# A change to a kernel

A Trainium2 kernel in raw Bass. Each change is traced through the code before it is run; then its result is given, and at the end why.

## The inputs

The reference program's inputs, by name, type and shape:

~~~text
L0_attn_x: float32 [8, 256, 128]
L0_attn_wq: float32 [1024, 128]
L0_attn_w_kv_down: float32 [64, 128]
L0_attn_w_k_up: float32 [1024, 64]
L0_attn_w_v_up: float32 [1024, 64]
L0_attn_wo: float32 [128, 1024]
L0_ffn_gate_w: float32 [128, 8]
L0_ffn_gate_b: float32 [8]
L0_ffn_w1: float32 [8, 128, 512]
L0_ffn_b1: float32 [8, 512]
L0_ffn_w2: float32 [8, 512, 128]
L0_ffn_b2: float32 [8, 128]
~~~

## The kernel

This version passes the check below. Parts that the changes do not touch are left out, as marked.

~~~python
from contextlib import ExitStack
import numpy as np
import concourse.bass as bass
from concourse import mybir
F32 = mybir.dt.float32
F32R = mybir.dt.float32r
BF16 = mybir.dt.bfloat16
I32 = mybir.dt.int32
U32 = mybir.dt.uint32
ALU = mybir.AluOpType
ACT = mybir.ActivationFunctionType
X_AXIS = mybir.AxisListType.X
P = 128
B, S, C = 8, 256, 128
NT = B * S // P
H, HD = 16, 64
HALF = HD // 2
LAT = 64
NG = 4
HPG = H // NG
NP = H // 2
NI = 2 * NG
E, FF = 8, 512
FB = FF // P
TOP_K = 2
NR = NT + E - 2
FW = FF + FB
LN_EPS = 1e-5
NEG = -1e30
SW = P + S
NQ = 4
TQ = NT // NQ
QW = TQ * P
DW = LAT + E
LEAD = 5
G_LEAD = LEAD * NP
TURNS = ((0, 2), (2, 4), (4, 8), (8, 12), (12, 16))
W_PARTS = NG
TWO_J = 20
COUNT_SLOT = 18
SCATTER_SLOT = 22
GATHER_SLOT = G_LEAD + 3
GATHER_ORDER = (10, 11, 0, 1, 2, 3, 12, 13, 4, 5, 6, 7, 8, 9, 14, 15)
FINALS = {48: 0, 50: 5, 52: 1, 54: 2, 56: 3, 58: 6, 60: 4}
FINAL_ORDER = tuple(FINALS.values()) + (7,)
Z_PART = 18
def host_constants():
    f = np.float32
    inv = (f(1.0) / f(10000.0) ** (np.arange(0, HD, 2, dtype=f) / f(HD))).astype(f)
    ang = np.arange(S, dtype=f)[None, :] * np.tile(inv, HPG)[:, None]
# ... lines 51 to 63 left out
def wait(eng, s, v):
    if not isinstance(v, int) or v > 0:
        eng.wait_ge(s, v)
def build(nc, x, wqT, w_dgT, w_kupT, w_vup, woT, gate_b, w1, b1, w2, b2,
          c_rot, c_ident, c_mask, c_before, c_expert, c_excl, c_incl, c_tile, out):
    with ExitStack() as ctx:
        def sb(name, shape, dt=F32):
            return ctx.enter_context(nc.sbuf_tensor(name, shape, dt))
        def sem(name):
            return ctx.enter_context(nc.semaphore(name))
        bank = [ctx.enter_context(nc.psum_tensor(f"bank{i}", [P, 512], F32)) for i in range(8)]
        s_bank, t_bank, j_bank, w_bank, o_bank, y_bank = bank[0:2], bank[2:4], bank[4], bank[5], bank[6], bank[7]
        sorted_x = nc.dram_tensor("sorted_x", [NR * P, C], F32).ap()
        sorted_g = nc.dram_tensor("sorted_g", [NR * P, C], F32).ap()
        ident = sb("ident", [P, P])
        eye2 = sb("eye2", [P, LAT], F32R)
        mask = sb("mask", [P, SW])
        x_sb = sb("x_sb", [P, NT, C])
# ... lines 82 to 106 left out
        pexp = sb("pexp", [P, 2, 2, SW])
        probs = sb("probs", [P, 2, 2, SW])
        probsT = sb("probsT", [P, 2, 2, SW])
        ctxT = sb("ctxT", [P, NP, S])
        y_keep = sb("y_keep", [P, LEAD, 2 * C])
        gated = sb("gated", [P, 2 * C])
        res = sb("res", [P, 2 * C])
        wdg = sb("wdg", [C, DW])
        wdg_h = sb("wdg_h", [C, DW], F32R)
        wdg_l = sb("wdg_l", [C, DW], F32R)
        z = sb("z", [P, NR, C])
        wv_sb = z[:, 0:4, :].rearrange("p n c -> p (n c)").rearrange("p (n l) -> p n l", l=LAT)
        wo_sb = z[:, 4:12, :]
# ... lines 120 to 151 left out
        wkup = w1_sb[:, H * HD:2 * H * HD]
# ... lines 153 to 155 left out
        NC_IN = 5
# ... lines 157 to 159 left out
        wk_in = [sem(f"wk_in{i}") for i in range(2)]
# ... lines 161 to 165 left out
        m_in = sem("m_in")
# ... lines 167 to 184 left out
        vo_done = sem("vo_done")
# ... lines 186 to 196 left out
        tile_ready = sem("tile_ready")
# ... lines 198 to 209 left out
        probsT_ready = sem("probsT_ready")
        pv_done = sem("pv_done")
        ctx_ready = sem("ctx_ready")
        y_step = sem("y_step")
        y_read = sem("y_read")
        res_ready = sem("res_ready")
        out_done = sem("out_done")
        xs_in = sem("xs_in")
        xsT_done = sem("xsT_done")
        xsT_ready = sem("xsT_ready")
        h_done = sem("h_done")
        hid_ready = sem("hid_ready")
        w1_ready = sem("w1_ready")
# ... lines 223 to 228 left out
        w_part = [slice(i * S, (i + 1) * S) for i in range(W_PARTS)]
        def program(start, slot, finish, experts):
            start()
            for g in range(B * NP):
                if g == G_LEAD:
                    finish(LEAD - 1)
                    experts()
                slot(g)
            finish(B - 1)
        def scaler(g, i, k):
            busy = SCATTER_SLOT <= g - 1 < SCATTER_SLOT + NT or GATHER_SLOT <= g - 1 < GATHER_SLOT + NT
            return "pool" if k or not busy else ("vector", "scalar")[i]
        def take_turns(eng, g, i, k):
            if g and scaler(g - 1, i, k) != scaler(g, i, k):
                eng.wait_ge(probs_ready[i][k], g)
        def turned_to(u):
            t0, t1 = TURNS[u]
            return (bank[0], o_bank, w_bank, w_bank, w_bank)[u][:, 0:(t1 - t0) * P]
        def latents_to(u):
            t0, t1 = TURNS[u]
            return (bank[1], bank[0], w_bank, w_bank, w_bank)[u][0:DW, 0:(t1 - t0) * P]
        def tokens(u):
            return slice(TURNS[u][0] * P, TURNS[u][1] * P)
        def logits_at(u):
            return slice(0, QW) if u > 1 else tokens(u)
        def over_tiles(eng, step):
            step(-1, 1)
            step(0, 0)
            step(1, 1)
            with eng.Fori(1, NR // 2 - 1) as m:
                step(2 * m, 0)
                step(2 * m + 1, 1)
            step(NR - 2, 0)
            step(NR - 1, 1)
        def experts_of(engine, first, count):
            return nc.values_load_multi_w_load_instructions(
                tile_e[0:1, bass.ds(first, count)], engines=[engine], min_val=0, max_val=E - 1)[1]
        def has(t, lead):
            return not isinstance(t, int) or 0 <= t + lead < NR
        def bank_of(m):
            return bank[4 + m % 2] if m < NI or m - NI >= TWO_J else j_bank
        half_rows = [slice(HD * i, HD * i + HD) for i in range(2)]
        block = ctx.enter_context(nc.Block())
        def place_halves(eng, n, halves):
            for half in halves:
                for pair in range(2):
                    eng.dma_start(qk_sb[half::2, :, 2 * (n % NG) + pair, :],
                                  staged[HD * pair:HD * pair + HD, n % 2, half]).then_inc(qk_in[n % NG], 16)
        @block.sync
        def _(sp):
            def place(n, halves=(0, 1)):
                sp.wait_ge(staged_ready, 2 * n + 2)
                wait(sp, scores_done, 2 * n + 2 - NP)
                place_halves(sp, n, halves)
            def start():
                xv = x.rearrange("b (n p) c -> p (b n) c", p=P)
                def rows_in(u):
                    n = slice(*TURNS[u])
                    sp.dma_start(x_sb[:, n, :], xv[:, n, :]).then_inc(x_in[u], 16)
                rows_in(0)
                sp.dma_start(wq_in[:, 0:S], wqT[:, 0:S]).then_inc(wq_in_done[0], 16)
                sp.dma_start(rot[:], c_rot).then_inc(rot_in, 16)
                rows_in(1)
                sp.dma_start(wq_in[:, S:], wqT[:, S:]).then_inc(wq_in_done[1], 16)
                sp.dma_start(wv_sb, w_vup).then_inc(w_in, 16)
                sp.dma_start(wo_sb, woT).then_inc(w_in, 16)
                sp.dma_start(mask[:, 0:P], c_mask).then_inc(m_in, 16)
                sp.dma_start(mask[:, 2 * P:3 * P], c_mask).then_inc(m_in, 16)
                sp.dma_start(gb[:], gate_b.rearrange("(a e) -> a e", a=1).broadcast_to([P, E])).then_inc(gb_in, 16)
                rows_in(2)
                place(0, (0,))
                place(1)
                rows_in(3)
                place(2)
                rows_in(4)
                place(3)
                for dst, src in ((cex[:], c_expert), (cexcl[:], c_excl), (cincl[:], c_incl),
                                 (cbef, c_before), (ctile[:], c_tile[0:1])):
                    sp.dma_start(dst, src).then_inc(c_in, 16)
            def expert_weights(k):
                if k == 0:
                    sp.wait_ge(wq_low, W_PARTS)
                    sp.wait_ge(wk_low, W_PARTS)
                    w1_view = w1_sb[:].rearrange("p (e f) -> p e f", e=E)
                    sp.dma_start(w1_view[:, :, 0:FF], w1.rearrange("e c f -> c e f")).then_inc(f_in, 16)
                    sp.dma_start(w1_view[:, :, FF:FW], b1).then_inc(f_in, 16)
                elif k == 1:
                    for i in range(FB):
                        sp.dma_start(w2_sb[:, i], w2.rearrange("e (k p) c -> k p e c", p=P)[i]).then_inc(f_in, 16)
                else:
                    sp.dma_start(b2_all[:], b2.rearrange("e c -> (e c)").rearrange("(a n) -> a n", a=1)
                                 .broadcast_to([P, E * C])).then_inc(fb_in, 16)
                    sp.wait_ge(zero_ready, 1)
                    sp.dma_start(sorted_x.rearrange("(j p) c -> p j c", p=P),
                                 zeros.unsqueeze(1).broadcast_to([P, NR, C])).then_inc(zero_out, 16)
            def store(k):
                b = FINAL_ORDER[k]
                sp.wait_ge(res_ready, k + 1)
                sp.dma_start(out[b].rearrange("(n p) c -> p n c", p=P),
                             res[:].rearrange("p (n c) -> p n c", c=C)).then_inc(out_done, 16)
            def load(first, last):
                sp.dma_start(z[:, first:last, :],
                             sorted_x.rearrange("(j p) c -> p j c", p=P)[:, first:last, :]).then_inc(xs_in, 16)
            def slot(g):
                if g in FINALS:
                    store(FINAL_ORDER.index(FINALS[g]))
                if g == G_LEAD - 1:
                    sp.wait_ge(scattered, 16 * NT)
                    load(0, 4)
                    sp.wait_ge(xs_in, 16)
                    load(4, NR)
                if g % 2 and g + NI < B * NP:
                    place((g + NI) // 2)
                if g in (1, 3, 5):
                    expert_weights(g // 2)
            def finish(b):
                if b == B - 1:
                    store(B - 1)
            def experts():
                for q, n in enumerate((slice(0, Z_PART), slice(Z_PART, NR))):
                    sp.wait_ge(g_ready, q + 1)
                    sp.dma_start(sorted_g.rearrange("(j p) c -> p j c", p=P)[:, n, :], z[:, n, :]).then_inc(g_out, 16)
            program(start, slot, finish, experts)
            sp.wait_ge(out_done, 16 * B)
        @block.gpsimd
        def _(pool):
            def rotated(m):
                n = m // 2
                pool.wait_ge(rope_done, m + 1)
                if n >= 2:
                    pool.wait_ge(qk_in[(n - 2) % NG], 64 * ((n - 2) // NG + 1))
                pool.tensor_tensor(staged[:, n % 2, :, m % 2, :], rot_out[:, m % 2, :, 0:S], rot_out[:, m % 2, :, S:2 * S],
                                   op=ALU.add).then_inc(staged_ready, 1)
            def scale(g):
                for i in range(2):
                    for k, c in enumerate(rows):
                        if scaler(g, i, k) == "pool":
                            take_turns(pool, g, i, k)
                            pool.wait_ge(rden_ready, g + 1)
                            wait(pool, probsT_done, 2 * g - 3 + i)
                            pool.tensor_scalar(probs[:, g % 2, i, c], pexp[:, g % 2, i, c], rden[:, g % 2, i, k:k + 1],
                                               1.0, ALU.mult, ALU.mult).then_inc(probs_ready[i][k], 1)
            def scatter(n):
                if n == 0:
                    pool.wait_ge(zero_out, 16)
                    pool.wait_ge(pos_ready, 1)
                pool.indirect_dma_start(
                    out=sorted_x, out_offset=bass.IndirectOffsetOnAxis(ap=pos[:, n:n + 1], axis=0),
                    in_=xn[:, n, :], in_offset=None).then_inc(scattered, 16)
            def gather(n):
                pool.wait_ge(scattered, 16 * NT)
                pool.wait_ge(g_out, 32)
                pool.indirect_dma_start(
                    out=gate[:, n, :], out_offset=None, in_=sorted_g,
                    in_offset=bass.IndirectOffsetOnAxis(ap=pos[:, n:n + 1], axis=0)).then_inc(g_in[n // 2], 16)
            def rstd(u):
                n = slice(*TURNS[u])
                pool.wait_ge(var_ready, u + 1)
                pool.tensor_tensor(rstd_all[:, n], veps[:, n], halfneg[:, n], op=ALU.pow).then_inc(rstd_ready, 1)
            def key_low(i):
                c = w_part[i]
                pool.wait_ge(wk_high, i + 1)
                pool.tensor_tensor(wk_l[:, c], wkup[:, c], wk_h[:, c].bitcast(F32), op=ALU.subtract).then_inc(wk_low, 1)
            def start():
                pool.memset(halfneg[:], -0.5)
                pool.memset(zeros, 0.0).then_inc(zero_ready, 1)
                pool.memset(mask[:, P:2 * P], 0.0).then_inc(zero_ready, 1)
                pool.wait_ge(zero_ready, 2)
                rstd(0)
                key_low(0)
                rstd(1)
                key_low(1)
                key_low(2)
                rotated(0)
                rotated(1)
                key_low(3)
                for m in range(2, 7):
                    rotated(m)
                scale(0)
                rotated(7)
            def slot(g):
                if g + 1 < B * NP and g != G_LEAD:
                    scale(g + 1)
                if SCATTER_SLOT <= g < SCATTER_SLOT + NT:
                    scatter(g - SCATTER_SLOT)
                if GATHER_SLOT <= g < GATHER_SLOT + NT:
                    gather(GATHER_ORDER[g - GATHER_SLOT])
                if g + NI < B * NP:
                    rotated(g + NI)
                if g in (1, 5, 9):
                    rstd(2 + g // 4)
            def finish(b):
                if b == LEAD - 1:
                    scale(G_LEAD + 1)
            def experts():
                ids = [None] * 2
                def own_weights(t, i):
                    wait(pool, h_done, t - 1)
                    wait(pool, hid_ready, t - 1)
                    pool.tensor_copy(w1_own[:, i, :], w1_sb[:, bass.ds(ids[i] * FW, FW)]).then_inc(w1_ready, 1)
                def step(t, i):
                    if has(t, 2):
                        if i == 0:
                            ids[:] = experts_of(mybir.EngineType.Pool, t + 2, 2)
                        own_weights(t + 2, i)
                pool.wait_ge(tile_ready, 1)
                pool.wait_ge(f_in, 16 * (2 + FB))
                ids[:] = experts_of(mybir.EngineType.Pool, 0, 2)
                own_weights(0, 0)
                own_weights(1, 1)
                step(0, 0)
                step(1, 1)
                with pool.Fori(1, NR // 2 - 1) as m:
                    step(2 * m, 0)
                    step(2 * m + 1, 1)
            program(start, slot, finish, experts)
        @block.vector
        def _(dve):
            step = [0]
            def then(ins):
                step[0] += 1
                ins.then_inc(dve_step, 1)
                dve.wait_ge(dve_step, step[0])
            def rotate(m):
                dve.wait_ge(proj_done, m + 1)
                wait(dve, staged_ready, m - 1)
                dve.tensor_tensor(rot_out[:, m % 2], bank_of(m)[:].unsqueeze(1).broadcast_to([P, 2, 2 * S]), rot[:],
                                  op=ALU.mult).then_inc(rope_done, 1)
            def row_max(g):
                dve.wait_ge(scores_done, g + 1)
                wait(dve, exp_done, 2 * g - 2)
                for i in range(2):
                    for k, c in enumerate(rows):
                        t = dve.tensor_tensor_reduce(masked[:, g % 2, i, c], s_bank[i][:, c], mask[:, c], -1.0, -NEG * 1e8,
                                                     ALU.add, ALU.min, negmax[:, g % 2, i, k:k + 1])
                    t.then_inc(masked_ready, 1)
            def denominators(g):
                dve.wait_ge(exp_done, 2 * g + 2)
                dve.reciprocal(rden[:, g % 2].rearrange("p i k -> p (i k)"),
                               rowsum[:, g % 2].rearrange("p i k -> p (i k)")).then_inc(rden_ready, 1)
            def scale(g):
                for i in range(2):
                    for k, c in enumerate(rows):
                        if scaler(g, i, k) == "vector":
                            take_turns(dve, g, i, k)
                            dve.wait_ge(rden_ready, g + 1)
                            wait(dve, probsT_done, 2 * g - 3 + i)
                            dve.tensor_scalar(probs[:, g % 2, i, c], pexp[:, g % 2, i, c], rden[:, g % 2, i, k:k + 1],
                                              None, ALU.mult).then_inc(probs_ready[i][k], 1)
            def stats(u, first=0, last=TQ):
                tiles = range(*TURNS[u])[first:last]
                dve.wait_ge(x_in[u], 16)
                for n in tiles:
                    m = dve.bn_stats(st6[:, n, :], x_sb[:, n, :])
                then(m)
                for n in tiles:
                    m = dve.bn_aggr(mv[:, n, :], st6[:, n, :])
                then(m)
            def variances(u):
                n = slice(*TURNS[u])
                dve.tensor_scalar(veps[:, n], mv[:, n, 1], LN_EPS, None, ALU.add).then_inc(var_ready, 1)
            def normalise(u):
                dve.wait_ge(rstd_ready, u + 1)
                for n in range(*TURNS[u]):
                    dve.tensor_scalar(xn[:, n, :], x_sb[:, n, :], mv[:, n, 0:1], rstd_all[:, n:n + 1],
                                      ALU.subtract, ALU.mult).then_inc(xn_ready, 1)
            def turned_low(u):
                dve.wait_ge(xT_high, u + 1)
                c = tokens(u)
                dve.tensor_tensor(xnT_l[:, c], turned_to(u), xnT_h[:, c].bitcast(F32), op=ALU.subtract).then_inc(xT_low, 1)
            def latents_low(u):
                dve.wait_ge(latT_high, u + 1)
                c = tokens(u)
                dve.tensor_tensor(latT[LAT:P, c], latents_to(u)[0:LAT, :], latT[0:LAT, c].bitcast(F32),
                                  op=ALU.subtract).then_inc(latT_low, 1)
# ... lines 504 to 511 left out
            def best(q):
                dve.wait_ge(lg_ready, q + 1)
                for k in range(q * TQ, (q + 1) * TQ):
                    last = dve.max(top[:, k, :], lg[:, k, :])
                then(last)
            def best_at(q):
                for k in range(q * TQ, (q + 1) * TQ):
                    last = dve.max_index(topi[:, k, :], top[:, k, :], lg[:, k, :])
                then(last)
# ... lines 521 to 539 left out
            def places():
                then(dve.tensor_tensor(rank[:], rank[:], hot[:], op=ALU.mult))
                then(dve.tensor_reduce(place_f[:], rank[:], X_AXIS, ALU.add))
                dve.tensor_copy(pos[:], place_f[:]).then_inc(pos_ready, 1)
            def tile_experts():
                then(dve.tensor_tensor(cmp[:], cum[0:1, 1, :].unsqueeze(1).broadcast_to([1, NR, E]), ctile[:], op=ALU.is_le))
                then(dve.tensor_reduce(tef[:], cmp[:], X_AXIS, ALU.add))
                dve.tensor_scalar(tile_e[:], tef[:], float(E - 1), None, ALU.min).then_inc(tile_ready, 1)
            def weight_low(s_high, v, lo, hi, whole, k, s_low):
                dve.wait_ge(s_high, v)
                dve.scalar_tensor_tensor(out=lo, in0=whole, scalar=k, in1=hi.bitcast(F32), op0=ALU.mult,
                                         op1=ALU.subtract).then_inc(s_low, 1)
            def query_low(i):
                c = w_part[i]
                weight_low(wq_high, i + 1, wq_l[:, c], wq_h[:, c], wq_in[:, c], HD ** -0.5, wq_low)
            def start():
                dve.memset(ones16[:], 1.0).then_inc(hot_ready, 1)
                stats(0)
                variances(0)
                weight_low(wd_high, 1, wdg_l[:], wdg_h[:], wdg[:], 1.0, wd_low)
                stats(1)
                variances(1)
                normalise(0)
                query_low(0)
                turned_low(0)
                latents_low(0)
                dve.wait_ge(rot_in, 16)
                rotate(0)
                rotate(1)
                normalise(1)
                query_low(1)
                turned_low(1)
                rotate(2)
                query_low(2)
                latents_low(1)
                rotate(3)
                query_low(3)
                rotate(4)
                rotate(5)
                dve.wait_ge(m_in, 32)
                dve.wait_ge(zero_ready, 2)
                row_max(0)
                rotate(6)
                row_max(1)
                denominators(0)
                rotate(7)
                logits(0)
            def take_y(b):
                dve.wait_ge(y_step, NP * b + NP)
                dve.tensor_copy(y_keep[:, b, :], y_bank[:, 0:2 * C]).then_inc(y_read, 1)
            def finalise(b):
                k = FINAL_ORDER.index(b)
                dve.wait_ge(g_in[b], 32)
                g2 = gate[:, 2 * b:2 * b + 2, :].rearrange("p n c -> p (n c)")
                if b >= LEAD:
                    dve.wait_ge(y_step, NP * b + NP)
                    m = dve.tensor_tensor(gated[:], y_bank[:, 0:2 * C], g2, op=ALU.mult)
                    m.then_inc(y_read, 1)
                    dve.wait_ge(y_read, b + 1)
                else:
                    then(dve.tensor_tensor(gated[:], y_keep[:, b, :], g2, op=ALU.mult))
                wait(dve, out_done, 16 * k)
                dve.tensor_tensor(res[:], gated[:], x_sb[:, 2 * b:2 * b + 2, :].rearrange("p n c -> p (n c)"),
                                  op=ALU.add).then_inc(res_ready, 1)
            def slot(g):
                if g % NP == 2 and 0 < g // NP < LEAD:
                    take_y(g // NP - 1)
                if g in FINALS and FINALS[g] >= LEAD:
                    finalise(FINALS[g])
# ... lines 609 to 613 left out
                    logits(g // 4)
                if g + 2 < B * NP:
                    row_max(g + 2)
                if g + 1 < B * NP and g != G_LEAD:
                    denominators(g + 1)
                    scale(g + 1)
                if g + NI < B * NP:
                    rotate(g + NI)
                if g == 0:
                    stats(2, 0, 2)
                if g == 1:
                    stats(2, 2, 4)
                    variances(2)
                if g == 2:
# ... lines 628 to 661 left out
                if g == COUNT_SLOT + 3:
                    places()
                if g == COUNT_SLOT + 4:
                    tile_experts()
                if g in FINALS and FINALS[g] < LEAD:
                    finalise(FINALS[g])
            def finish(b):
                if b == B - 1:
                    finalise(b)
                else:
                    denominators(G_LEAD + 1)
                    scale(G_LEAD + 1)
            def experts():
                def turned_rows(t, i):
                    dve.wait_ge(xsT_done, t + 1)
                    wait(dve, h_done, t - 1)
                    dve.tensor_copy(xsT[:, i, :], bank[i][:, 0:P]).then_inc(xsT_ready, 1)
                ids = [None] * 2
                dve.wait_ge(tile_ready, 1)
                dve.wait_ge(fb_in, 16)
                def step_of(t, i):
                    if has(t, 2):
                        turned_rows(t + 2, i)
                    if has(t, 0) and i == 0:
                        ids[:] = experts_of(mybir.EngineType.DVE, t, 2)
                    if has(t, 0):
                        dve.wait_ge(e_done, t + 1)
                        dve.tensor_tensor(z[:, bass.ds(t, 1), :].rearrange("p a c -> p (a c)"), bank[6 + i][:, 0:C],
                                          b2_all[:, bass.ds(ids[i] * C, C)], op=ALU.add).then_inc(z_ready, 1)
                turned_rows(0, 0)
                take_y(LEAD - 1)
                over_tiles(dve, step_of)
            program(start, slot, finish, experts)
        @block.scalar
        def _(act):
            def exponentials(g, i):
                act.wait_ge(masked_ready, 2 * g + i + 1)
                for k, c in enumerate(rows):
                    wait(act, probs_ready[i][k], g - 1)
                    e = act.activation(pexp[:, g % 2, i, c], masked[:, g % 2, i, c], ACT.Exp,
                                       bias=negmax[:, g % 2, i, k:k + 1], scale=-1.0,
                                       accum_out=rowsum[:, g % 2, i, k:k + 1])
                e.then_inc(exp_done, 1)
            def scale(g):
                for i in range(2):
                    for k, c in enumerate(rows):
                        if scaler(g, i, k) == "scalar":
                            take_turns(act, g, i, k)
                            act.wait_ge(rden_ready, g + 1)
                            wait(act, probsT_done, 2 * g - 3 + i)
                            act.mul(probs[:, g % 2, i, c], pexp[:, g % 2, i, c],
                                    rden[:, g % 2, i, k:k + 1]).then_inc(probs_ready[i][k], 1)
            def turned_probs(g):
                wait(act, pv_done, g - 1)
                for i in range(2):
                    act.wait_ge(probsT_done, 2 * g + i + 1)
                    act.copy(probsT[:, g % 2, i, :], t_bank[i][:, 0:SW]).then_inc(probsT_ready, 1)
            def ctx_out(g):
                act.wait_ge(pv_done, g + 1)
                wait(act, y_step, g + 1 - NP)
                act.copy(ctxT[:, g % NP, :], o_bank[:, 0:S]).then_inc(ctx_ready, 1)
            def turned(u):
                act.wait_ge(xT_done, u + 1)
                act.copy(xnT_h[:, tokens(u)], turned_to(u)).then_inc(xT_high, 1)
            def latents_high(u):
                act.wait_ge(latT_done, u + 1)
                act.copy(latT[0:LAT, tokens(u)], latents_to(u)[0:LAT, :]).then_inc(latT_high, 1)
            def logits_out(u):
                act.wait_ge(latT_done, u + 1)
                wait(act, lat_turned, u - 1)
                act.copy(lgT[LAT:DW, logits_at(u)], latents_to(u)[LAT:DW, :]).then_inc(lgT_ready, 1)
            def latents_copied(q):
                src = y_bank if q == 0 else w_bank
                act.wait_ge(lat_turned, q + 1)
                act.copy(lat_all[:, q * TQ:(q + 1) * TQ, :].rearrange("p n l -> p (n l)"),
                         src[:, 0:TQ * LAT]).then_inc(lat_copied, 1)
            def query_high(i):
                c = w_part[i]
                act.wait_ge(wq_in_done[min(i, 1)], 16)
                act.mul(wq_h[:, c], wq_in[:, c], HD ** -0.5).then_inc(wq_high, 1)
            def key_high(i):
                c = w_part[i]
                act.wait_ge(wk_in[min(i, 1)], 16)
                act.copy(wk_h[:, c], wkup[:, c]).then_inc(wk_high, 1)
            def start():
                act.dma_start(wdg[:], w_dgT).then_inc(wd_in, 16)
                act.dma_start(ident[:], c_ident).then_inc(id_in, 16)
                act.dma_start(wkup[:, 0:S], w_kupT[:, 0:S]).then_inc(wk_in[0], 16)
                act.dma_start(wkup[:, S:], w_kupT[:, S:]).then_inc(wk_in[1], 16)
                act.wait_ge(wd_in, 16)
                act.copy(wdg_h[:], wdg[:]).then_inc(wd_high, 1)
                query_high(0)
                key_high(0)
                act.wait_ge(id_in, 16)
                act.copy(eye2[0:LAT, :], ident[0:LAT, 0:LAT])
                act.copy(eye2[LAT:P, :], ident[LAT:P, LAT:P]).then_inc(eye_ready, 1)
                turned(0)
                latents_high(0)
                query_high(1)
                key_high(1)
                query_high(2)
                key_high(2)
                act.wait_ge(staged_ready, 2)
                place_halves(act, 0, (1,))
                turned(1)
                query_high(3)
                key_high(3)
                latents_high(1)
                logits_out(0)
                logits_out(1)
                act.wait_ge(vo_done, 1)
                for i in range(2):
                    act.copy(vo_sb[:, 4 * i:4 * i + 4, :].rearrange("p n c -> p (n c)"), bank[2 + i][:]).then_inc(vo_ready, 1)
                latents_copied(0)
                exponentials(0, 0)
                exponentials(0, 1)
            def slot(g):
                if g in (4, 8, 12):
                    turned(g // 4 + 1)
                if g in (5, 9, 13):
                    latents_high(g // 4 + 1)
                if g in (7, 11, 15):
                    latents_copied(g // 4)
                if g == COUNT_SLOT + 1:
                    act.wait_ge(cnt_done, 1)
                    act.copy(counts[:], w_bank[:, 0:(NT + 1) * E]).then_inc(cnt_read, 1)
                more = g + 1 < B * NP and g != G_LEAD
                if more:
                    exponentials(g + 1, 0)
                if g > 1 and g not in (G_LEAD, G_LEAD + 1):
                    ctx_out(g - 2)
                if more:
                    exponentials(g + 1, 1)
                turned_probs(g)
                if more:
                    scale(g + 1)
                if g in (5, 9, 13):
                    logits_out(g // 4 + 1)
            def finish(b):
                g = NP * b + NP
                ctx_out(g - 2)
                if g == G_LEAD:
                    exponentials(g + 1, 0)
                ctx_out(g - 1)
                if g == G_LEAD:
                    exponentials(g + 1, 1)
                    scale(g + 1)
            def experts():
                def step(t, i):
                    if has(t, 1):
                        act.wait_ge(h_done, t + 2)
                        wait(act, e_done, t)
                        o = 1 - i
                        for k in range(FB):
                            a = act.activation(hidT[:, o, k, :], bank[4 + o][:, k * P:(k + 1) * P], ACT.Gelu,
                                               bias=w1_own[:, o, FF + k:FF + k + 1])
                        a.then_inc(hid_ready, 1)
                over_tiles(act, step)
                for n in (slice(0, Z_PART), slice(Z_PART, NR)):
                    act.wait_ge(z_ready, n.stop)
                    act.activation(z[:, n, :], z[:, n, :], ACT.Silu, scale=float(TOP_K)).then_inc(g_ready, 1)
            program(start, slot, finish, experts)
        @block.tensor
        def _(pe):
# ... lines 826 to 830 left out
            def project(m):
                b, n, g = m // NI, m % NI, m - NI
                wait(pe, rope_done, m if 0 <= g <= TWO_J else m - 1)
                if g == TWO_J + 1:
                    pe.wait_ge(cnt_read, 1)
                for half in range(2):
                    c = slice((2 * (n // 2) + half) * P, (2 * (n // 2) + half + 1) * P)
                    o, t = bank_of(m)[:, half * S:(half + 1) * S], slice(b * S, (b + 1) * S)
                    if n % 2 == 0:
                        last = split_matmul(o, (wq_h[:, c], wq_l[:, c]), (xnT_h[:, t], xnT_l[:, t]))
                    else:
                        pe.matmul(o, wk_h[:, c], latT[:, t], start=True, stop=False)
                        last = pe.matmul(o, wk_l[:, c], latT[:, t], start=False, stop=True)
                last.then_inc(proj_done, 1)
            def scores(g):
                p = g % NP
                if p % 2 == 0:
                    pe.wait_ge(qk_in[p // 2], 64 * (g // NP) + 64)
                wait(pe, masked_ready, 2 * g)
                for i, r in enumerate(half_rows):
                    pe.matmul(s_bank[i][:, P:SW], qk_sb[r, 0, p, P:S], qk_sb[r, 1, p, :], start=True, stop=True)
                for i, r in enumerate(half_rows):
                    m = pe.matmul(s_bank[i][:, 0:P], qk_sb[r, 0, p, 0:P], qk_sb[r, 1, p, 0:P], start=True, stop=True)
                m.then_inc(scores_done, 1)
            def turn(g):
                for i in range(2):
                    wait(pe, probsT_ready, 2 * g + i - 1)
                    for k in range(3):
                        if k < 2:
                            pe.wait_ge(probs_ready[i][k], g + 1)
                        t = pe.transpose(t_bank[i][:, k * P:(k + 1) * P], probs[:, g % 2, i, k * P:(k + 1) * P], ident[:])
                    t.then_inc(probsT_done, 1)
            def values(g):
                b = g // NP
                if g == G_LEAD:
                    pe.wait_ge(z_ready, NR)
                wait(pe, ctx_ready, g)
                pe.wait_ge(probsT_ready, 2 * g + 2)
                for i, r in enumerate(half_rows):
                    pe.matmul(o_bank[r, 0:S], lat_all[:, 2 * b, :], probsT[:, g % 2, i, 0:S], start=True, stop=False)
                for i, r in enumerate(half_rows):
                    m = pe.matmul(o_bank[r, P:S], lat_all[:, 2 * b + 1, :], probsT[:, g % 2, i, S:SW], start=False, stop=True)
                m.then_inc(pv_done, 1)
            def output(g):
                b, p = g // NP, g % NP
                if p == 0:
                    wait(pe, y_read, b)
                if g == 0:
                    pe.wait_ge(lg_ready, 1)
                pe.wait_ge(ctx_ready, g + 1)
                for i in range(2):
                    m = pe.matmul(y_bank[:, i * C:(i + 1) * C], ctxT[:, p, i * P:(i + 1) * P], vo_sb[:, p, :],
                                  start=(p == 0 and i == 0), stop=(p == NP - 1), skip_group_check=True)
                m.then_inc(y_step, 1)
            def turn_rows(u):
                if u == 2:
                    pe.wait_ge(rope_done, NI)
                elif u > 2:
                    pe.wait_ge(lat_copied, u - 1)
                    pe.wait_ge(lg_ready, u - 1)
                for k, n in enumerate(range(*TURNS[u])):
                    pe.wait_ge(xn_ready, n + 1)
                    t = pe.transpose(turned_to(u)[:, k * P:(k + 1) * P], xn[:, n, :], ident[:])
                t.then_inc(xT_done, 1)
            def latents(u):
                if u == 0:
                    pe.wait_ge(wd_low, 1)
                pe.wait_ge(xT_low, u + 1)
                c = tokens(u)
                split_matmul(latents_to(u), (wdg_h[:], wdg_l[:]), (xnT_h[:, c], xnT_l[:, c])).then_inc(latT_done, 1)
            def turn_latents(q):
                pe.wait_ge(latT_low, q + 2)
                pe.wait_ge(lgT_ready, q + 2)
                if q == 0:
                    pe.wait_ge(eye_ready, 1)
                o = y_bank if q == 0 else w_bank
                for n in range(TQ):
                    k = (TQ * q + n) * P
                    pe.matmul(o[:, n * LAT:(n + 1) * LAT], latT[:, k:k + P], eye2[:], start=True, stop=True)
                for n in range(TQ):
                    m = pe.transpose(o[:, TQ * LAT + n * E:TQ * LAT + (n + 1) * E], lgT[LAT:DW, n * P:(n + 1) * P],
                                     ident[LAT:DW, LAT:DW])
                m.then_inc(lat_turned, 1)
# ... lines 914 to 921 left out
                              hot16[:, n:n + 1, :].broadcast_to([P, NT - 1 - n, E]),
                              start=False, stop=(n == NT - 2), skip_group_check=True)
                for n in range(NT):
                    m = pe.matmul(w_bank[:, NT * E:(NT + 1) * E], ones16[:], hot16[:, n, :], start=False, stop=(n == NT - 1),
                                  skip_group_check=True)
                m.then_inc(cnt_done, 1)
            def value_output_weights():
                pe.wait_ge(w_in, 32)
                for h in range(H):
                    r = slice(HD * (h % 2), HD * (h % 2) + HD)
                    m = pe.matmul(bank[2 + h // 8][r, (h // 2 % 4) * C:(h // 2 % 4 + 1) * C], wv_sb[r, h // 2, :],
                                  wo_sb[r, h // 2, :], start=True, stop=True)
                m.then_inc(vo_done, 1)
            def start():
                pe.wait_ge(id_in, 16)
                turn_rows(0)
                latents(0)
                pe.wait_ge(wq_low, 1)
                project(0)
                pe.wait_ge(wk_low, 1)
                pe.wait_ge(latT_low, 1)
                project(1)
                turn_rows(1)
                pe.wait_ge(wq_low, 2)
                project(2)
                latents(1)
                pe.wait_ge(wk_low, 2)
                project(3)
                value_output_weights()
                pe.wait_ge(wq_low, 3)
                project(4)
                turn_latents(0)
                pe.wait_ge(wk_low, 3)
                project(5)
                scores(0)
                pe.wait_ge(wq_low, 4)
                project(6)
                scores(1)
                pe.wait_ge(wk_low, 4)
                project(7)
                pe.wait_ge(vo_ready, 2)
                pe.wait_ge(lat_copied, 1)
            def slot(g):
                if g + 2 < B * NP:
                    scores(g + 2)
                if g + NI < B * NP:
                    project(g + NI)
                turn(g)
                if g in (3, 7, 11):
                    turn_rows(g // 4 + 2)
                if g in (4, 8, 12):
                    latents(g // 4 + 1)
                if g in (6, 10, 14):
                    turn_latents(g // 4)
                if g == COUNT_SLOT:
                    count_tokens()
                if g > 1 and g not in (G_LEAD, G_LEAD + 1):
                    output(g - 2)
                if g > 0 and g != G_LEAD:
                    values(g - 1)
            def turn_tile(t, i):
                wait(pe, xsT_ready, t - 1)
                pe.transpose(bank[i][:, 0:P], z[:, t, :], ident[:]).then_inc(xsT_done, 1)
            def finish(b):
                g = NP * b + NP
                output(g - 2)
                values(g - 1)
                if g == G_LEAD:
                    pe.wait_ge(masked_ready, 2 * G_LEAD + 4)
                    pe.wait_ge(xs_in, 16)
                    turn_tile(0, 0)
                output(g - 1)
            def experts():
                pe.wait_ge(tile_ready, 1)
                pe.wait_ge(f_in, 16 * (2 + FB))
                pe.wait_ge(rope_done, NI * (LEAD + 1))
                ids = [None] * 2
                def step(t, i):
                    o = 1 - i
                    if has(t, 1):
                        pe.wait_ge(xsT_ready, t + 2)
                        pe.wait_ge(w1_ready, t + 2)
                        wait(pe, hid_ready, t)
                        for k in range(FB):
                            m = pe.matmul(bank[4 + o][:, k * P:(k + 1) * P], w1_own[:, o, k * P:(k + 1) * P], xsT[:, o, :],
                                          start=True, stop=True)
                        m.then_inc(h_done, 1)
                    if has(t, 2):
                        turn_tile(t + 2, i)
                    if has(t, 0) and i == 0:
                        ids[:] = experts_of(mybir.EngineType.PE, t, 2)
                    if has(t, 0):
                        e = ids[i]
                        pe.wait_ge(hid_ready, t + 1)
                        if t == 1:
                            pe.wait_ge(xs_in, 32)
                            pe.wait_ge(y_read, LEAD)
                        wait(pe, z_ready, t - 1)
                        for k in range(FB):
                            m = pe.matmul(bank[6 + i][:, 0:C], hidT[:, i, k, :],
                                          w2_sb[:, k, :, :].rearrange("p e c -> p (e c)")[:, bass.ds(e * C, C)],
                                          start=(k == 0), stop=(k == FB - 1))
                        m.then_inc(e_done, 1)
                for t in range(-1, NR):
                    step(t, t % 2)
            program(start, slot, finish, experts)
def kernel(**inputs):
# ... lines 1029 to 1032 left out
    arrays = {
# ... lines 1034 to 1036 left out
        "w_kupT": np.tile(by_half(g["L0_attn_w_k_up"]), (2, 1)),
# ... lines 1038 to 1048 left out
    aps = {k: nc.dram_tensor(f"in_{k}", v.shape, mybir.dt.from_np(v.dtype), kind="ExternalInput").ap()
           for k, v in arrays.items()}
    out = nc.dram_tensor("out", (B, S, C), F32, kind="ExternalOutput").ap()
# ... lines 1052 to 1055 left out
~~~

## The check

Each version is built for the chip and then run in the instruction-level simulator with its race detector on. The run must end, and the outputs must be finite and agree with the reference within bounds. A version can fail by a data race, a semaphore race, a deadlock, NaN or inf, wrong values, a read of memory that it has not written, or a refusal by the build. The simulator fills memory that was never written with NaN and refuses most reads of bytes that still belong to an earlier tile.

## Change 1, to the kernel above

~~~diff
--- before.py
+++ after.py
@@ -110,7 +110,7 @@
         ctxT = sb("ctxT", [P, NP, S])
         y_keep = sb("y_keep", [P, LEAD, 2 * C])
         gated = sb("gated", [P, 2 * C])
-        res = sb("res", [P, 2 * C])
+        res = sb("res", [P, 2, 2 * C])
         wdg = sb("wdg", [C, DW])
         wdg_h = sb("wdg_h", [C, DW], F32R)
         wdg_l = sb("wdg_l", [C, DW], F32R)
@@ -237,6 +237,8 @@
             finish(B - 1)
         def scaler(g, i, k):
             busy = SCATTER_SLOT <= g - 1 < SCATTER_SLOT + NT or GATHER_SLOT <= g - 1 < GATHER_SLOT + NT
+            if g >= B * NP - 3:
+                return ("vector", "pool")[i]
             return "pool" if k or not busy else ("vector", "scalar")[i]
         def take_turns(eng, g, i, k):
             if g and scaler(g - 1, i, k) != scaler(g, i, k):
@@ -287,13 +289,14 @@
                     sp.dma_start(x_sb[:, n, :], xv[:, n, :]).then_inc(x_in[u], 16)
                 rows_in(0)
                 sp.dma_start(wq_in[:, 0:S], wqT[:, 0:S]).then_inc(wq_in_done[0], 16)
+                rows_in(1)
                 sp.dma_start(rot[:], c_rot).then_inc(rot_in, 16)
-                rows_in(1)
                 sp.dma_start(wq_in[:, S:], wqT[:, S:]).then_inc(wq_in_done[1], 16)
+                sp.dma_start(wkup[:, S:], w_kupT[:, S:]).then_inc(wk_in[1], 16)
+                sp.dma_start(mask[:, 0:P], c_mask).then_inc(m_in, 16)
+                sp.dma_start(mask[:, 2 * P:3 * P], c_mask).then_inc(m_in, 16)
                 sp.dma_start(wv_sb, w_vup).then_inc(w_in, 16)
                 sp.dma_start(wo_sb, woT).then_inc(w_in, 16)
-                sp.dma_start(mask[:, 0:P], c_mask).then_inc(m_in, 16)
-                sp.dma_start(mask[:, 2 * P:3 * P], c_mask).then_inc(m_in, 16)
                 sp.dma_start(gb[:], gate_b.rearrange("(a e) -> a e", a=1).broadcast_to([P, E])).then_inc(gb_in, 16)
                 rows_in(2)
                 place(0, (0,))
@@ -325,7 +328,7 @@
                 b = FINAL_ORDER[k]
                 sp.wait_ge(res_ready, k + 1)
                 sp.dma_start(out[b].rearrange("(n p) c -> p n c", p=P),
-                             res[:].rearrange("p (n c) -> p n c", c=C)).then_inc(out_done, 16)
+                             res[:, k % 2].rearrange("p (n c) -> p n c", c=C)).then_inc(out_done, 16)
             def load(first, last):
                 sp.dma_start(z[:, first:last, :],
                              sorted_x.rearrange("(j p) c -> p j c", p=P)[:, first:last, :]).then_inc(xs_in, 16)
@@ -409,17 +412,14 @@
             def slot(g):
                 if g + 1 < B * NP and g != G_LEAD:
                     scale(g + 1)
+                if g + NI < B * NP:
+                    rotated(g + NI)
                 if SCATTER_SLOT <= g < SCATTER_SLOT + NT:
                     scatter(g - SCATTER_SLOT)
                 if GATHER_SLOT <= g < GATHER_SLOT + NT:
                     gather(GATHER_ORDER[g - GATHER_SLOT])
-                if g + NI < B * NP:
-                    rotated(g + NI)
                 if g in (1, 5, 9):
                     rstd(2 + g // 4)
-            def finish(b):
-                if b == LEAD - 1:
-                    scale(G_LEAD + 1)
             def experts():
                 ids = [None] * 2
                 def own_weights(t, i):
@@ -436,12 +436,13 @@
                 ids[:] = experts_of(mybir.EngineType.Pool, 0, 2)
                 own_weights(0, 0)
                 own_weights(1, 1)
+                scale(G_LEAD + 1)
                 step(0, 0)
                 step(1, 1)
                 with pool.Fori(1, NR // 2 - 1) as m:
                     step(2 * m, 0)
                     step(2 * m + 1, 1)
-            program(start, slot, finish, experts)
+            program(start, slot, lambda b: None, experts)
         @block.vector
         def _(dve):
             step = [0]
@@ -557,20 +558,20 @@
                 stats(0)
                 variances(0)
                 weight_low(wd_high, 1, wdg_l[:], wdg_h[:], wdg[:], 1.0, wd_low)
+                normalise(0)
+                query_low(0)
                 stats(1)
                 variances(1)
-                normalise(0)
-                query_low(0)
                 turned_low(0)
+                normalise(1)
                 latents_low(0)
                 dve.wait_ge(rot_in, 16)
                 rotate(0)
-                rotate(1)
-                normalise(1)
                 query_low(1)
                 turned_low(1)
+                rotate(1)
+                query_low(2)
                 rotate(2)
-                query_low(2)
                 latents_low(1)
                 rotate(3)
                 query_low(3)
@@ -598,8 +599,8 @@
                     dve.wait_ge(y_read, b + 1)
                 else:
                     then(dve.tensor_tensor(gated[:], y_keep[:, b, :], g2, op=ALU.mult))
-                wait(dve, out_done, 16 * k)
-                dve.tensor_tensor(res[:], gated[:], x_sb[:, 2 * b:2 * b + 2, :].rearrange("p n c -> p (n c)"),
+                wait(dve, out_done, 16 * (k - 1))
+                dve.tensor_tensor(res[:, k % 2], gated[:], x_sb[:, 2 * b:2 * b + 2, :].rearrange("p n c -> p (n c)"),
                                   op=ALU.add).then_inc(res_ready, 1)
             def slot(g):
                 if g % NP == 2 and 0 < g // NP < LEAD:
@@ -617,8 +618,6 @@
                 if g + 1 < B * NP and g != G_LEAD:
                     denominators(g + 1)
                     scale(g + 1)
-                if g + NI < B * NP:
-                    rotate(g + NI)
                 if g == 0:
                     stats(2, 0, 2)
                 if g == 1:
@@ -665,12 +664,13 @@
                     tile_experts()
                 if g in FINALS and FINALS[g] < LEAD:
                     finalise(FINALS[g])
+                if g + NI < B * NP:
+                    rotate(g + NI)
             def finish(b):
                 if b == B - 1:
                     finalise(b)
                 else:
-                    denominators(G_LEAD + 1)
-                    scale(G_LEAD + 1)
+                    dve.wait_ge(tile_ready, 1)
             def experts():
                 def turned_rows(t, i):
                     dve.wait_ge(xsT_done, t + 1)
@@ -689,6 +689,8 @@
                         dve.tensor_tensor(z[:, bass.ds(t, 1), :].rearrange("p a c -> p (a c)"), bank[6 + i][:, 0:C],
                                           b2_all[:, bass.ds(ids[i] * C, C)], op=ALU.add).then_inc(z_ready, 1)
                 turned_rows(0, 0)
+                denominators(G_LEAD + 1)
+                scale(G_LEAD + 1)
                 take_y(LEAD - 1)
                 over_tiles(dve, step_of)
             program(start, slot, finish, experts)
@@ -747,7 +749,6 @@
                 act.dma_start(wdg[:], w_dgT).then_inc(wd_in, 16)
                 act.dma_start(ident[:], c_ident).then_inc(id_in, 16)
                 act.dma_start(wkup[:, 0:S], w_kupT[:, 0:S]).then_inc(wk_in[0], 16)
-                act.dma_start(wkup[:, S:], w_kupT[:, S:]).then_inc(wk_in[1], 16)
                 act.wait_ge(wd_in, 16)
                 act.copy(wdg_h[:], wdg[:]).then_inc(wd_high, 1)
                 query_high(0)
@@ -758,23 +759,23 @@
                 turned(0)
                 latents_high(0)
                 query_high(1)
+                turned(1)
                 key_high(1)
                 query_high(2)
                 key_high(2)
                 act.wait_ge(staged_ready, 2)
                 place_halves(act, 0, (1,))
-                turned(1)
+                latents_high(1)
                 query_high(3)
                 key_high(3)
-                latents_high(1)
                 logits_out(0)
                 logits_out(1)
+                latents_copied(0)
+                exponentials(0, 0)
+                exponentials(0, 1)
                 act.wait_ge(vo_done, 1)
                 for i in range(2):
                     act.copy(vo_sb[:, 4 * i:4 * i + 4, :].rearrange("p n c -> p (n c)"), bank[2 + i][:]).then_inc(vo_ready, 1)
-                latents_copied(0)
-                exponentials(0, 0)
-                exponentials(0, 1)
             def slot(g):
                 if g in (4, 8, 12):
                     turned(g // 4 + 1)
@@ -792,6 +793,8 @@
                     ctx_out(g - 2)
                 if more:
                     exponentials(g + 1, 1)
+                if g == B * NP - 1:
+                    ctx_out(g - 1)
                 turned_probs(g)
                 if more:
                     scale(g + 1)
@@ -799,7 +802,8 @@
                     logits_out(g // 4 + 1)
             def finish(b):
                 g = NP * b + NP
-                ctx_out(g - 2)
+                if g == G_LEAD:
+                    ctx_out(g - 2)
                 if g == G_LEAD:
                     exponentials(g + 1, 0)
                 ctx_out(g - 1)
@@ -925,29 +929,31 @@
                     m = pe.matmul(w_bank[:, NT * E:(NT + 1) * E], ones16[:], hot16[:, n, :], start=False, stop=(n == NT - 1),
                                   skip_group_check=True)
                 m.then_inc(cnt_done, 1)
-            def value_output_weights():
+            def value_output_weights(first, last):
                 pe.wait_ge(w_in, 32)
-                for h in range(H):
-                    r = slice(HD * (h % 2), HD * (h % 2) + HD)
+                for h in range(first, last):
+                    r = half_rows[h % 2]
                     m = pe.matmul(bank[2 + h // 8][r, (h // 2 % 4) * C:(h // 2 % 4 + 1) * C], wv_sb[r, h // 2, :],
                                   wo_sb[r, h // 2, :], start=True, stop=True)
-                m.then_inc(vo_done, 1)
+                if last == H:
+                    m.then_inc(vo_done, 1)
             def start():
                 pe.wait_ge(id_in, 16)
                 turn_rows(0)
                 latents(0)
                 pe.wait_ge(wq_low, 1)
                 project(0)
+                turn_rows(1)
                 pe.wait_ge(wk_low, 1)
                 pe.wait_ge(latT_low, 1)
                 project(1)
-                turn_rows(1)
                 pe.wait_ge(wq_low, 2)
                 project(2)
                 latents(1)
+                value_output_weights(0, 4)
                 pe.wait_ge(wk_low, 2)
                 project(3)
-                value_output_weights()
+                value_output_weights(4, 8)
                 pe.wait_ge(wq_low, 3)
                 project(4)
                 turn_latents(0)
@@ -956,9 +962,11 @@
                 scores(0)
                 pe.wait_ge(wq_low, 4)
                 project(6)
+                value_output_weights(8, 12)
                 scores(1)
                 pe.wait_ge(wk_low, 4)
                 project(7)
+                value_output_weights(12, H)
                 pe.wait_ge(vo_ready, 2)
                 pe.wait_ge(lat_copied, 1)
             def slot(g):
@@ -966,7 +974,8 @@
                     scores(g + 2)
                 if g + NI < B * NP:
                     project(g + NI)
-                turn(g)
+                if g < B * NP - 2:
+                    turn(g)
                 if g in (3, 7, 11):
                     turn_rows(g // 4 + 2)
                 if g in (4, 8, 12):
@@ -979,6 +988,8 @@
                     output(g - 2)
                 if g > 0 and g != G_LEAD:
                     values(g - 1)
+                if g >= B * NP - 2:
+                    turn(g)
             def turn_tile(t, i):
                 wait(pe, xsT_ready, t - 1)
                 pe.transpose(bank[i][:, 0:P], z[:, t, :], ident[:]).then_inc(xsT_done, 1)
~~~

### Trace

1. Inventory, in diff order.
- `res` goes from [P, 256] to [P, 2, 256] F32 (+1 KiB per partition).
- `scaler`: for g >= 61, i=0 is on vector and i=1 on pool.
- SP start: `rows_in(1)` is issued earlier, `wkup[:, S:]` moves here from ACT, and the mask loads precede `wv_sb`/`wo_sb`.
- `store` reads `res[:, k % 2]`.
- Pool slot: `rotated` precedes scatter/gather. `scale(G_LEAD + 1)` moves from `finish` into `experts`.
- DVE start is reordered. `finalise` waits for `16 * (k - 1)` on `out_done`. `rotate` goes to the end of the slot. `denominators`/`scale(41)` move into `experts`.
- ACT start is reordered (vo copies last). `ctx_out(62)` moves into slot 63.
- PE: `value_output_weights` is split in four, `turn_rows(1)` comes earlier, and `turn` comes later for g = 62, 63.

2. Scaler. Does the handover at g=61 order its engines? The gather busy window covers g = 44..59, so g=60 is all pool. At g=61 DVE takes i=0, and `eng.wait_ge(probs_ready[i][k], g)` waits for 61, meaning pool's scale(60) is done. `probsT_done` is waited to 2*61-3 = 119, which is turn(59) i=0, the previous user of that `probs` slot. At g=62 and 63 the owner does not change. Closed by `take_turns`.

3. SP start. `wk_in[1]` still has one 16-increment and one waiter value, in `key_high`. `wkup` is an outer-scope name, so SP sees it. Mask columns P:2P come from the pool memset, and `row_max(0)` follows both `m_in` 32 and `zero_ready` 2. `m_in` and `w_in` are waited only at their totals.

4. Start as a machine, looking for a cycle.
- DVE: normalise(0) needs rstd(0). normalise(1) needs rstd(1), which sits behind `key_low(0)` on pool. That needs `key_high(0)`, which ACT does before `turned(0)`.
- PE: turn_rows(0), latents(0), project(0), then turn_rows(1) into bank 6 on `xn_ready` 4.
- DVE latents_low(0) needs ACT latents_high(0), and project(1) follows it. rotate(0) needs `proj_done` 1.
- ACT query_high(1), turned(1) need `xT_done` 2, which PE gives before project(1). DVE turned_low(1) then precedes rotate(1), whose `proj_done` 2 needs, behind turn_rows(1), only wk_low 1 and latT_low 1.
- ACT waits `staged_ready` 2, which is pool rotated(1), behind key_low(2). Its key_high(2) precedes that ACT wait. No cycle.
- latents(1) writes bank 0 after `xT_low` 2, so both readers of the turned rows are done. scores(0) into banks 0 and 1 follows `lgT_ready` 2 and `latT_low` 2.

5. The split weights. Heads 0..7 write bank 2 and heads 8..15 bank 3, at disjoint rows/columns, each `start=True, stop=True`. `vo_done` rises only at `last == H`. Could ACT's late copy meet turn(0) in those banks? `pe.wait_ge(vo_ready, 2)` stands before slot 0. exponentials(0) now precede the copies, and need scores(0) alone, already issued before the last split part. Nothing remains open here.

6. Moved rotation. Pool slot g needs `rope_done` g+9 from the end of DVE slot g. project(g+8) needs at most rotate(g+7), from slot g-1. Could finalise hold rotate back for ever? finalise(0) at slot 48 needs tiles 0 and 1, gathered in slots 45 and 46; b=1 at 52 uses 47 and 48; b=2 at 54 uses 51 and 52. Each gather lies in an earlier pool slot, so those waits clear. scatter(0) at 22 needs `pos_ready` from DVE slot 21. Several DVE slot lines (628 to 661) are left out, so their exact order against `rotate` is not judged.

7. The lead boundary. DVE waits `tile_ready`, which it incremented in slot 22. turned_rows(0,0) needs turn_tile(0,0), issued in PE `finish` after `masked_ready` 84. denominators(41) needs `exp_done` 84 from ACT's `finish`, where exponentials wait `probs_ready` 40, so the old `rden` slot has been read. Pool's scale(41) follows two weight copies with `h_done` targets below 1. No loop among these waits.

8. The tail. PE slot 63: output(61), values(62), turn(63). ACT slot 63: ctx_out(61), ctx_out(62) on `pv_done` 63, then turned_probs(63) on `probsT_done` 128. `finish` does ctx_out(63) alone, PE output(62), values(63), output(63). Each `ctx_out` runs once, in order. In slot 62, values(61) needs `probsT_ready` 124, from turn(61), which still comes early. Closes.

9. The output buffer. DVE: `wait(dve, out_done, 16 * (k - 1))`, then writes `res[:, k % 2]`. SP: `sp.wait_ge(res_ready, k + 1)`, then the store with `out_done` +16.
- k=0: target -16, skipped; slot 0 written; store 0 issued.
- k=1: target 0, skipped; slot 1 written; store 1 may issue with store 0 still in flight, since SP never waits on `out_done` between them.
- k=2: target 16, meant as store 0 done, before slot 0 is overwritten. Stores 0 and 1 can both be in flight on one semaphore.
- Middle, k=4: target 48 with stores 2 and 3 possibly open. Last, k=7: target 96 with stores 5 and 6.

10. Does queue order make 16 mean store 0? The Trainium skill (DMA: Bandwidth & Descriptors) says that one DMA's engines finish independently, that completion is not FIFO per issuing engine, and that two in-flight DMAs on one semaphore can fill each other's count. So eight increments from store 0 and eight from store 1 can meet the 16 while store 0 still reads `res[:, 0]`. Before the change `16 * k` was every issued store, so no other increment could meet it.

11. Does another line order store 1 after store 0? Store 1 waits `res_ready` 2, raised by finalise(1), whose `out_done` wait is skipped. SP's place between them waits on `staged_ready` and `scores_done`, neither of which follows a store. By contrast `load` has `sp.wait_ge(xs_in, 16)` between two loads on a partially waited semaphore. `out_done` has nothing of that kind. The question ends as a fault.

12. Weighing. Steps 2 to 8 give no certain cycle or unordered access in printed lines. Step 9 gives an ambiguous wait, first at k=2 (g=52), whatever the real timing. The overwrite of `res` is its consequence, and comes second to the wait itself. The forecast is a semaphore race on `out_done`; the remaining chance of a pass is a detector that treats one queue's stores as completing in order.

Verdict before the run: it fails with a semaphore race (chance of passing: 17 in 100).

### Result

The version failed with a semaphore race.

~~~text
SemaphoreRace: DVE (I-2394) waits for semaphore $171 out_done >= 16, which can be met by SP (I-253) (incremented it to 16) and also by SP (I-261) (incremented it to 32): on hardware the wait may pass after either.
~~~

## Trying a fix

Steps 9 to 11 found this: DVE's `out_done >= 16` is the k=2 wait, and the SP increments to 16 and 32 (I-253, I-261) are stores 0 and 1. A repair needs a count per `res` half; one semaphore for each keeps both stores in flight.

~~~diff
--- before.py
+++ after.py
@@ -214,5 +214,5 @@
         y_read = sem("y_read")
         res_ready = sem("res_ready")
-        out_done = sem("out_done")
+        out_done = [sem(f"out_done{i}") for i in range(2)]
         xs_in = sem("xs_in")
         xsT_done = sem("xsT_done")
@@ -329,5 +329,5 @@
                 sp.wait_ge(res_ready, k + 1)
                 sp.dma_start(out[b].rearrange("(n p) c -> p n c", p=P),
-                             res[:, k % 2].rearrange("p (n c) -> p n c", c=C)).then_inc(out_done, 16)
+                             res[:, k % 2].rearrange("p (n c) -> p n c", c=C)).then_inc(out_done[k % 2], 16)
             def load(first, last):
                 sp.dma_start(z[:, first:last, :],
@@ -353,5 +353,6 @@
                     sp.dma_start(sorted_g.rearrange("(j p) c -> p j c", p=P)[:, n, :], z[:, n, :]).then_inc(g_out, 16)
             program(start, slot, finish, experts)
-            sp.wait_ge(out_done, 16 * B)
+            for i in range(2):
+                sp.wait_ge(out_done[i], 16 * B // 2)
         @block.gpsimd
         def _(pool):
@@ -600,5 +601,5 @@
                 else:
                     then(dve.tensor_tensor(gated[:], y_keep[:, b, :], g2, op=ALU.mult))
-                wait(dve, out_done, 16 * (k - 1))
+                wait(dve, out_done[k % 2], 16 * (k // 2))
                 dve.tensor_tensor(res[:, k % 2], gated[:], x_sb[:, 2 * b:2 * b + 2, :].rearrange("p n c -> p (n c)"),
                                   op=ALU.add).then_inc(res_ready, 1)
~~~

At k=2 only store 0 can have raised `out_done[0]`; store 2 waits for `res_ready` 3, which follows that wait. The same holds up to k=7, and each half ends at 64. One more semaphore is needed, so the total must still fit. The likelier risk is a second fault in the reordered start or around left-out lines, which the first stop may have hidden; the printed waits suggest none. Chance of passing: 84 in 100.

The patched version passed the check.

The run confirms that one semaphore per `res` half cures the fault; a chip did not run it. A count per half is not the only repair, as the try has it: a wait for `16 * k` on the one semaphore would also be sound, but then two stores could not be in flight. The four places that use `out_done` changed together. Each count now covers only its own half, so two stores may still be open, and nothing else of the change is given up. The feared second fault did not appear. The total of semaphores did fit. The printed lines show no other place to mend.

## Why change 1 failed

The deciding rule is in the Trainium skill (DMA: Bandwidth & Descriptors): a DMA's engines finish independently, and two in-flight DMAs on one semaphore fill each other's count. Before the change, `wait(dve, out_done, 16 * k)` counted every store issued so far, so no other store could meet it.

A chip could be harmed too: k=2 may overwrite `res[:, 0]` while store 0 still reads it, putting batch 1's values into `out[0]` (not run).

The trace in hindsight. The forecast before the first run was right; steps 9 to 11 decided it.

Step 11 is false in "raised by finalise(1)": k=1 is batch 5, so `finalise(5)` at g=50 raises `res_ready` to 2; `finalise(1)` is k=2. Step 5 is false in "need scores(0) alone": `row_max(0)` also waits for `m_in` 32 and `zero_ready` 2. Step 4 is false in saying that `query_high(1)` needs `xT_done` 2: it waits for `wq_in_done[1]`, and of the two only `turned(1)` waits for `xT_done`. None of these changes the finding.

The result settles step 12's doubt: for this wait the checker does not treat SP's stores 0 and 1 as finishing in order. Step 6 left `rotate` unjudged against lines 628 to 661; the patched version passed with that order unchanged.

To carry over. When a staging buffer gains a second slot so that two stores can be in flight, recount every wait on their shared completion semaphore: a target below the total issued so far can be met by the wrong store, unless each store that the target leaves out is ordered after the stores that it counts, as `sp.wait_ge(xs_in, 16)` orders the second `load` after the first.
